# A change to a kernel

A Trainium2 kernel in Tile for eight cores. Each change is traced through the code before it is run; then its result is given, and at the end why.

## The inputs

From the reference program:

~~~python
kernel_name = 'mk_flamingo_gated_d1_seqx_r8_c419df'
~~~

The reference program's inputs, by name, type and shape, before any split over the cores:

~~~text
x: bfloat16 [8, 256, 128]
ctx_1024: bfloat16 [8, 512, 128]
g_xattn: bfloat16 [1]
g_ffn: bfloat16 [1]
L0_xattn_ln_gamma: bfloat16 [128]
L0_xattn_ln_beta: bfloat16 [128]
L0_xattn_w_q: bfloat16 [128, 1024]
L0_xattn_w_kv: bfloat16 [128, 2048]
L0_xattn_w_out: bfloat16 [1024, 128]
L0_xattn_b_out: bfloat16 [128]
L0_xattn_gate: bfloat16 [1]
L0_ffn_gate_w: bfloat16 [128, 8]
L0_ffn_w1: bfloat16 [8, 128, 512]
L0_ffn_w2: bfloat16 [8, 512, 128]
~~~

## The kernel

This version passes the check below.

~~~python
from concourse import bass, mybir
from concourse.libnrt import PhysicalAddress, get_dma_mask_from_physical, logical_to_physical_core_id
_AX = ("core_a", "core_b", "hbm")
F32 = mybir.dt.float32
BF = mybir.dt.bfloat16
ACT = mybir.ActivationFunctionType
ALU = mybir.AluOpType
X = mybir.AxisListType.X
def input_shard_spec():
    return {"x": (_AX, None, None), "ctx_1024": (_AX, None, None)}
def kernel(tc, ins, outs):
    nc = tc.nc
    out = outs[0]
    V, S, G, T = nc.vector, nc.scalar, nc.gpsimd, nc.tensor
    NP = 8
    CAP = 160.0
    with (
        tc.sbuf_pool(name="const", bufs=1) as cp,
        tc.sbuf_pool(name="work", bufs=3) as wp,
        tc.psum_pool(name="ps_s", bufs=2) as pss,
        tc.psum_pool(name="ps_j", bufs=2) as psj,
        tc.psum_pool(name="ps_v", bufs=1) as psv,
        tc.psum_pool(name="ps_o", bufs=1) as pso,
    ):
        S.preload_act_table_set("natural_log_exp_and_others")
        x_sb = cp.tile([128, 2, 128], BF, name="x_sb")
        ctx_sb = cp.tile([128, 4, 128], BF, name="ctx_sb")
        wq = cp.tile([128, 1024], BF, name="wq")
        wkv = cp.tile([128, 2048], BF, name="wkv")
        wo = cp.tile([128, 8, 128], BF, name="wo")
        w1 = cp.tile([128, 8, 512], BF, name="w1")
        w2 = cp.tile([128, 8, 4, 128], BF, name="w2")
        gw = cp.tile([128, 8], BF, name="gw")
        gb = cp.tile([128, 2], BF, name="gb")
        brow = cp.tile([1, 128], BF, name="brow")
        gts = cp.tile([128, 3], BF, name="gts")
        nc.sync.dma_start(out=x_sb[:], in_=ins["x"][0].rearrange("(p q) d -> p q d", q=2))
        nc.scalar.dma_start(out=ctx_sb[:], in_=ins["ctx_1024"][0].rearrange("(p k) d -> p k d", k=4))
        nc.sync.dma_start(out=wkv[:, 0:1024], in_=ins["L0_xattn_w_kv"][:, 0:1024])
        nc.scalar.dma_start(out=wq[:], in_=ins["L0_xattn_w_q"][:, :])
        nc.sync.dma_start(out=wkv[:, 1024:2048], in_=ins["L0_xattn_w_kv"][:, 1024:2048])
        G.dma_start(out=gb[:, 0:1], in_=ins["L0_xattn_ln_gamma"][:].unsqueeze(1))
        G.dma_start(out=gb[:, 1:2], in_=ins["L0_xattn_ln_beta"][:].unsqueeze(1))
        G.dma_start(out=gts[:, 0:1], in_=ins["g_xattn"][:].partition_broadcast(128))
        G.dma_start(out=gts[:, 1:2], in_=ins["L0_xattn_gate"][:].partition_broadcast(128))
        G.dma_start(out=gts[:, 2:3], in_=ins["g_ffn"][:].partition_broadcast(128))
        G.dma_start(out=brow[:], in_=ins["L0_xattn_b_out"][:].unsqueeze(0))
        G.dma_start(out=gw[:], in_=ins["L0_ffn_gate_w"][:, :])
        nc.sync.dma_start(out=wo[:], in_=ins["L0_xattn_w_out"].rearrange("(c p) d -> p c d", p=128))
        nc.sync.dma_start(out=w1[:], in_=ins["L0_ffn_w1"].rearrange("e d f -> d e f"))
        nc.sync.dma_start(out=w2[:], in_=ins["L0_ffn_w2"].rearrange("e (c p) d -> p e c d", p=128))
        ident = cp.tile([128, 128], BF, name="ident")
        identf = cp.tile([128, 128], F32, name="identf")
        tri_i = cp.tile([128, 128], BF, name="tri_i")
        tri_s = cp.tile([128, 128], BF, name="tri_s")
        ones = cp.tile([128, 128], BF, name="ones")
        wgt = cp.tile([128, 2, 8], F32, name="wgt")
        epst = cp.tile([128, 1], F32, name="epst")
        G.memset(ones[:], 1.0)
        G.memset(epst[:], 1e-5)
        G.affine_select(out=ident[:], in_=ones[:], compare_op=ALU.is_equal, fill=0.0, base=0, pattern=[[-1, 128]], channel_multiplier=1)
        G.affine_select(out=tri_i[:], in_=ones[:], compare_op=ALU.is_ge, fill=0.0, base=0, pattern=[[1, 128]], channel_multiplier=-1)
        G.affine_select(out=tri_s[:], in_=ones[:], compare_op=ALU.is_gt, fill=0.0, base=0, pattern=[[1, 128]], channel_multiplier=-1)
        G.tensor_copy(identf[:], ident[:])
        G.iota(wgt[:], pattern=[[0, 2], [-1, 8]], base=8, channel_multiplier=0, allow_small_or_imprecise_dtypes=True)
        every = cp.tile([128, 8, 256], BF, name="every")
        G.memset(every[:], 0.0)
        allc = cp.tile([1, 8, 8], F32, name="allc")
        G.memset(allc[:], 0.0)
        vaug = cp.tile([128, 4, 16, 65], BF, name="vaug")
        V.memset(vaug[:, :, :, 64:65], 1.0)
        pid = nc.partition_id()
        tabd = nc.inline_tensor(_rank_table(), name="rank_table")
        rmask = cp.tile([1, 8, 8], F32, name="rmask")
        G.dma_start(out=rmask[:], in_=tabd[bass.ds(pid, 1), :].rearrange("a (r e) -> a r e", e=8))
        tg = cp.tile([128, 3], F32, name="tg")
        S.activation(tg[:], gts[:], ACT.Exp, scale=2.0)
        V.tensor_scalar_add(tg[:], tg[:], 1.0)
        V.reciprocal(tg[:], tg[:])
        V.tensor_scalar(tg[:], tg[:], -2.0, 1.0, op0=ALU.mult, op1=ALU.add)
        gx = cp.tile([128, 1], F32, name="gx")
        V.tensor_mul(gx[:], tg[:, 0:1], tg[:, 1:2])
        gbf = cp.tile([128, 2], F32, name="gbf")
        V.tensor_copy(gbf[:], gb[:])
        ctxT = cp.tile([128, 512], BF, name="ctxT")
        tp = psj.tile([128, 4, 128], BF, name="tp", tag="pj")
        for k in range(4):
            T.transpose(tp[:, k, :], ctx_sb[:, k, :], ident[:])
        V.tensor_copy(ctxT[:], tp[:].rearrange("p a b -> p (a b)"))
        st = cp.tile([128, 2, 6], F32, name="st")
        mv = cp.tile([128, 2, 2], F32, name="mv")
        r1 = cp.tile([128, 2], F32, name="r1")
        v2 = cp.tile([128, 2], F32, name="v2")
        xh = cp.tile([128, 2, 128], BF, name="xh")
        for q in range(2):
            V.bn_stats(st[:, q, :], x_sb[:, q, :])
            V.bn_aggr(mv[:, q, :], st[:, q, :])
        S.activation(r1[:], mv[:, :, 1], ACT.Ln, bias=epst[:])
        S.activation(r1[:], r1[:], ACT.Exp, scale=-0.5)
        V.tensor_mul(v2[:], r1[:], r1[:])
        V.tensor_mul(v2[:], v2[:], mv[:, :, 1])
        S.activation(v2[:], v2[:], ACT.Ln, bias=epst[:])
        S.activation(v2[:], v2[:], ACT.Exp, scale=-0.5)
        V.tensor_mul(r1[:], r1[:], v2[:])
        for q in range(2):
            V.tensor_scalar(xh[:, q, :], x_sb[:, q, :], mv[:, q, 0:1], r1[:, q:q + 1], op0=ALU.subtract, op1=ALU.mult)
        xT = cp.tile([128, 256], BF, name="xT")
        tx = psj.tile([128, 2, 128], BF, name="tx", tag="pj")
        for q in range(2):
            T.transpose(tx[:, q, :], xh[:, q, :], ident[:])
        V.tensor_scalar(xT[:], tx[:].rearrange("p a b -> p (a b)"), gbf[:, 0:1], gbf[:, 1:2], op0=ALU.mult, op1=ALU.add)
        qT = cp.tile([128, NP, 256], BF, name="qT")
        kT = cp.tile([128, NP, 512], BF, name="kT")
        def proj_qk(p):
            a = psj.tile([128, 512], F32, name="kq", tag="pj")
            T.matmul(a[:], wkv[:, p * 128:(p + 1) * 128], ctxT[:], start=True, stop=True)
            V.tensor_copy(kT[:, p, :], a[:])
            b = psj.tile([128, 256], F32, name="qq", tag="pj")
            T.matmul(b[:], wq[:, p * 128:(p + 1) * 128], xT[:], start=True, stop=True)
            V.tensor_copy(qT[:, p, :], b[:])
        def proj_v(half):
            for k in range(4):
                a = psj.tile([128, 8, 64], F32, name="vv", tag="pj")
                T.matmul(a[:], ctxT[:, k * 128:(k + 1) * 128], wkv[:, 1024 + half * 512:1536 + half * 512], start=True, stop=True)
                V.tensor_copy(vaug[:, k, half * 8:half * 8 + 8, 0:64], a[:])
        op = pso.tile([128, 2, 128], F32, name="op", tag="op")
        for q in range(2):
            T.matmul(op[:, q, :], ones[0:1, :], brow[:], start=(q == 0), stop=False, skip_group_check=True)
        def attn(p):
            pv = psv.tile([128, 2, 2, 65], F32, name="pv", tag="pv")
            for kh in range(2):
                sc = pss.tile([128, 2, 2, 256], F32, name="sc", tag="sc")
                for i in range(2):
                    kc = kh * 2 + i
                    for h in range(2):
                        T.matmul(sc[:, h, i, :], kT[h * 64:h * 64 + 64, p, kc * 128:(kc + 1) * 128], qT[h * 64:h * 64 + 64, p, :], start=True, stop=True)
                pt = wp.tile([128, 2, 2, 256], BF, name="pt", tag="pt")
                S.activation(pt[:], sc[:], ACT.Exp, scale=0.125)
                for i in range(2):
                    kc = kh * 2 + i
                    for h in range(2):
                        for q in range(2):
                            first = kh == 0 and i == 0 and h == 0 and q == 0
                            T.matmul(pv[:, q, h, :], pt[:, h, i, q * 128:(q + 1) * 128], vaug[:, kc, 2 * p + h, :], start=first, stop=(kc == 3), skip_group_check=True)
            rec = wp.tile([128, 2, 2, 1], F32, name="rec", tag="rec")
            V.reciprocal(rec[:], pv[:, :, :, 64:65])
            at = wp.tile([128, 2, 2, 64], BF, name="at", tag="at")
            V.tensor_tensor(at[:], pv[:, :, :, 0:64], rec[:].to_broadcast([128, 2, 2, 64]), op=ALU.mult)
            ta = psj.tile([128, 2, 128], BF, name="ta", tag="pj")
            for q in range(2):
                T.transpose(ta[:, q, :], at[:, q, :, :].rearrange("p h d -> p (h d)"), ident[:])
            aT = wp.tile([128, 2, 128], BF, name="aT", tag="aT")
            V.tensor_copy(aT[:], ta[:])
            for q in range(2):
                T.matmul(op[:, q, :], aT[:, q, :], wo[:, p, :], start=False, stop=(p == NP - 1), skip_group_check=True)
        proj_qk(0)
        proj_v(0)
        for p in range(NP):
            if p + 1 < NP:
                proj_qk(p + 1)
            if p == 2:
                proj_v(1)
            attn(p)
        x2 = cp.tile([128, 2, 128], F32, name="x2")
        V.scalar_tensor_tensor(x2[:], op[:], gx[:], x_sb[:], op0=ALU.mult, op1=ALU.add)
        st2 = cp.tile([128, 2, 6], F32, name="st2")
        mv2 = cp.tile([128, 2, 2], F32, name="mv2")
        r2 = cp.tile([128, 2], F32, name="r2")
        for q in range(2):
            V.bn_stats(st2[:, q, :], x2[:, q, :])
            V.bn_aggr(mv2[:, q, :], st2[:, q, :])
        S.activation(r2[:], mv2[:, :, 1], ACT.Ln, bias=epst[:])
        S.activation(r2[:], r2[:], ACT.Exp, scale=-0.5)
        xn = cp.tile([128, 2, 128], F32, name="xn")
        xnb = cp.tile([128, 2, 128], BF, name="xnb")
        for q in range(2):
            V.tensor_scalar(xn[:, q, :], x2[:, q, :], mv2[:, q, 0:1], r2[:, q:q + 1], op0=ALU.subtract, op1=ALU.mult)
        G.tensor_copy(xnb[:], xn[:])
        gwf = cp.tile([128, 8], F32, name="gwf")
        V.tensor_copy(gwf[:], gw[:])
        tn = psj.tile([128, 2, 128], F32, name="tn", tag="pj")
        for q in range(2):
            T.transpose(tn[:, q, :], xn[:, q, :], identf[:])
        xnT = cp.tile([128, 2, 128], F32, name="xnT")
        V.tensor_copy(xnT[:], tn[:])
        lg = psj.tile([128, 2, 8], F32, name="lg", tag="pj")
        for q in range(2):
            T.matmul(lg[:, q, :], xnT[:, q, :], gwf[:], start=True, stop=True)
        mx = cp.tile([128, 2, 1], F32, name="mx")
        V.reduce_max(mx[:], lg[:], axis=X)
        ls = cp.tile([128, 2, 8], F32, name="ls")
        V.tensor_tensor(ls[:], lg[:], mx[:].to_broadcast([128, 2, 8]), op=ALU.subtract)
        eq = cp.tile([128, 2, 8], F32, name="eq")
        V.scalar_tensor_tensor(eq[:], ls[:], 0.0, wgt[:], op0=ALU.is_ge, op1=ALU.mult)
        m2 = cp.tile([128, 2, 1], F32, name="m2")
        V.reduce_max(m2[:], eq[:], axis=X)
        oh = cp.tile([128, 2, 8], BF, name="oh")
        V.tensor_tensor(oh[:], wgt[:], m2[:].to_broadcast([128, 2, 8]), op=ALU.is_equal)
        pe = cp.tile([128, 2, 8], F32, name="pe")
        S.activation(pe[:], ls[:], ACT.Exp)
        pr = cp.tile([128, 2, 1], F32, name="pr")
        V.reduce_sum(pr[:], pe[:], axis=X)
        V.reciprocal(pr[:], pr[:])
        cn = psj.tile([128, 8], F32, name="cn", tag="pj")
        for q in range(2):
            T.matmul(cn[:], ones[:], oh[:, q, :], start=(q == 0), stop=(q == 1))
        cnt = cp.tile([1, 8], F32, name="cnt")
        V.tensor_copy(cnt[:], cn[0:1, :])
        with tc.collective(replica_groups=[list(range(8))], shared_outs=[allc[:]], sems=1) as cc:
            inc = cc.remote_dma_broadcast_einops(allc[:], cnt[:], remote_sem=cc.sems[0], repeat="R p c -> S p R c")
            cc.wait_inc(cc.sems[0], inc, acquire=[allc[:]])
        dg = cp.tile([128, 2, 8, 128], BF, name="dg")
        for q in range(2):
            V.tensor_tensor(dg[:, q], ident[:].unsqueeze(1).to_broadcast([128, 8, 128]), oh[:, q, :].unsqueeze(2).to_broadcast([128, 8, 128]), op=ALU.mult)
        xe = cp.tile([128, 8, 2, 128], BF, name="xe")
        for g in range(2):
            for q in range(2):
                a = psj.tile([128, 4, 128], F32, name="xm", tag="pj")
                T.matmul(a[:], xnb[:, q, :], dg[:, q, g * 4:g * 4 + 4, :], start=True, stop=True)
                S.copy(xe[:, g * 4:g * 4 + 4, q, :], a[:])
        acc = psv.tile([128, 2, 128], F32, name="acc", tag="pv")
        n = 0
        for e in range(8):
            for ch in range(2):
                h = pss.tile([128, 2, 2, 128], F32, name="h", tag="sc")
                for i in range(2):
                    c = ch * 2 + i
                    T.matmul(h[:, i], w1[:, e, c * 128:(c + 1) * 128], xe[:, e], start=True, stop=True)
                hb = wp.tile([128, 2, 2, 128], BF, name="hb", tag="hb")
                if n % 2 == 0:
                    S.activation(hb[:], h[:], ACT.Relu)
                else:
                    V.tensor_scalar_max(hb[:], h[:], 0.0)
                n += 1
                for i in range(2):
                    c = ch * 2 + i
                    for q in range(2):
                        T.matmul(acc[:, q, :], hb[:, i, q, :], w2[:, e, c, :], start=(e == 0 and c == 0 and q == 0), stop=(e == 7 and c == 3), skip_group_check=True)
        om = cp.tile([1, 8, 8], F32, name="om")
        V.tensor_mul(om[:], allc[:], rmask[:])
        off = cp.tile([1, 8], BF, name="off")
        offl = cp.tile([1, 8], BF, name="offl")
        offf = cp.tile([1, 8], F32, name="offf")
        V.reduce_sum(offf[:], om[:].rearrange("a r e -> a e r"), axis=X)
        V.tensor_copy(off[:], offf[:])
        V.tensor_sub(offl[:], offf[:], off[:])
        cu = psj.tile([128, 2, 8], F32, name="cu", tag="pj")
        for q in range(2):
            T.matmul(cu[:, q, :], ones[0:1, :], off[:], start=(q == 0), stop=False, skip_group_check=True)
            T.matmul(cu[:, q, :], ones[0:1, :], offl[:], start=False, stop=False, skip_group_check=True)
            T.matmul(cu[:, q, :], tri_i[:], oh[:, q, :], start=False, stop=False, skip_group_check=True)
            T.matmul(cu[:, q, :], tri_i[:] if q == 1 else tri_s[:], oh[:, 1 - q, :], start=False, stop=True, skip_group_check=True)
        ps_ = cp.tile([128, 2, 8], F32, name="ps_")
        V.tensor_mul(ps_[:], cu[:], oh[:])
        pos = cp.tile([128, 2, 1], F32, name="pos")
        V.reduce_sum(pos[:], ps_[:], axis=X)
        wt = cp.tile([128, 2], F32, name="wt")
        V.scalar_tensor_tensor(wt[:], pos[:, :, 0], CAP, pr[:, :, 0], op0=ALU.is_le, op1=ALU.mult)
        V.tensor_scalar_mul(wt[:], wt[:], tg[:, 2:3])
        y = cp.tile([128, 2, 128], BF, name="y")
        for q in range(2):
            V.scalar_tensor_tensor(y[:, q, :], acc[:, q, :], wt[:, q:q + 1], x2[:, q, :], op0=ALU.mult, op1=ALU.add)
        yf = y[:].rearrange("p q d -> p (q d)")
        with tc.collective(replica_groups=[list(range(8))], shared_outs=[every[:]], sems=1) as cc:
            for arm in tc.SwitchCoreId([mybir.EngineType.Pool], n=128):
                r = arm.logical % 8
                dst = logical_to_physical_core_id(arm.logical - r)
                pa = PhysicalAddress.from_phys(dst)
                mask = get_dma_mask_from_physical(int(arm) % 128, dst)
                cc.remote_dma(every[:, r, :], yf, remote_sem=cc.sems[0], pid=pa.pnc, routing_id=pa.rid, dma_engine_mask=mask)
                if r == 0:
                    total = 0
                    for rr in range(8):
                        src = logical_to_physical_core_id(arm.logical + rr)
                        total += bin(get_dma_mask_from_physical(src, dst)).count("1")
                    cc.wait_inc(cc.sems[0], total, acquire=[every[:]])
        nc.sync.dma_start(out=out[:, :, :].rearrange("r (p q) d -> p r (q d)", q=2), in_=every[:])
def _rank_table():
    import numpy as np
    t = np.zeros((8, 64), np.float32)
    for r in range(8):
        t[r, : r * 8] = 1.0
    return t
~~~

## The check

Each version is built for the chip and then run in the instruction-level simulator with its race detector on. The run must end, and the outputs must be finite and agree with the reference within bounds. A version can fail by a data race, a semaphore race, a deadlock, NaN or inf, wrong values, a read of memory that it has not written, or a refusal by the build. The simulator fills memory that was never written with NaN and refuses most reads of bytes that still belong to an earlier tile. Tile gives a tile its slot at its first write; tiles of one tag take their slots in the order in which the code first writes them, while other ready work may be reordered; a deadlock over slots is found when the kernel is built.

## Change 1, to the kernel above

~~~diff
--- before.py
+++ after.py
@@ -1,10 +1,13 @@
+import math
 from concourse import bass, mybir
 from concourse.libnrt import PhysicalAddress, get_dma_mask_from_physical, logical_to_physical_core_id
 _AX = ("core_a", "core_b", "hbm")
 F32 = mybir.dt.float32
 BF = mybir.dt.bfloat16
+I32 = mybir.dt.int32
 ACT = mybir.ActivationFunctionType
 ALU = mybir.AluOpType
+ENG = mybir.EngineType
 X = mybir.AxisListType.X
 def input_shard_spec():
     return {"x": (_AX, None, None), "ctx_1024": (_AX, None, None)}
@@ -14,19 +17,21 @@
     V, S, G, T = nc.vector, nc.scalar, nc.gpsimd, nc.tensor
     NP = 8
     CAP = 160.0
+    EPS = 1e-5
     with (
         tc.sbuf_pool(name="const", bufs=1) as cp,
         tc.sbuf_pool(name="work", bufs=3) as wp,
         tc.psum_pool(name="ps_s", bufs=2) as pss,
-        tc.psum_pool(name="ps_j", bufs=2) as psj,
-        tc.psum_pool(name="ps_v", bufs=1) as psv,
+        tc.psum_pool(name="ps_j", bufs=3) as psj,
         tc.psum_pool(name="ps_o", bufs=1) as pso,
+        tc.manual_schedule(engines={ENG.PE, ENG.Activation, ENG.DVE}),
     ):
         S.preload_act_table_set("natural_log_exp_and_others")
         x_sb = cp.tile([128, 2, 128], BF, name="x_sb")
         ctx_sb = cp.tile([128, 4, 128], BF, name="ctx_sb")
         wq = cp.tile([128, 1024], BF, name="wq")
-        wkv = cp.tile([128, 2048], BF, name="wkv")
+        wk = cp.tile([128, 1024], BF, name="wk")
+        wv = cp.tile([128, 1024], BF, name="wv")
         wo = cp.tile([128, 8, 128], BF, name="wo")
         w1 = cp.tile([128, 8, 512], BF, name="w1")
         w2 = cp.tile([128, 8, 4, 128], BF, name="w2")
@@ -36,156 +41,252 @@
         gts = cp.tile([128, 3], BF, name="gts")
         nc.sync.dma_start(out=x_sb[:], in_=ins["x"][0].rearrange("(p q) d -> p q d", q=2))
         nc.scalar.dma_start(out=ctx_sb[:], in_=ins["ctx_1024"][0].rearrange("(p k) d -> p k d", k=4))
-        nc.sync.dma_start(out=wkv[:, 0:1024], in_=ins["L0_xattn_w_kv"][:, 0:1024])
-        nc.scalar.dma_start(out=wq[:], in_=ins["L0_xattn_w_q"][:, :])
-        nc.sync.dma_start(out=wkv[:, 1024:2048], in_=ins["L0_xattn_w_kv"][:, 1024:2048])
-        G.dma_start(out=gb[:, 0:1], in_=ins["L0_xattn_ln_gamma"][:].unsqueeze(1))
-        G.dma_start(out=gb[:, 1:2], in_=ins["L0_xattn_ln_beta"][:].unsqueeze(1))
+        nc.sync.dma_start(out=wk[:], in_=ins["L0_xattn_w_kv"][:, 0:1024])
+        nc.scalar.dma_start(out=gb[:, 0:1], in_=ins["L0_xattn_ln_gamma"][:].unsqueeze(1))
+        nc.scalar.dma_start(out=gb[:, 1:2], in_=ins["L0_xattn_ln_beta"][:].unsqueeze(1))
+        nc.sync.dma_start(out=wq[:], in_=ins["L0_xattn_w_q"][:, :])
+        nc.sync.dma_start(out=wv[:], in_=ins["L0_xattn_w_kv"][:, 1024:2048])
+        nc.sync.dma_start(out=wo[:], in_=ins["L0_xattn_w_out"].rearrange("(c p) d -> p c d", p=128))
+        nc.sync.dma_start(out=w1[:], in_=ins["L0_ffn_w1"].rearrange("e d f -> d e f"))
+        nc.sync.dma_start(out=w2[:], in_=ins["L0_ffn_w2"].rearrange("e (p c) d -> p e c d", c=4))
+        ident = cp.tile([128, 128], BF, name="ident")
+        tri_i = cp.tile([128, 128], BF, name="tri_i")
+        tri_s = cp.tile([128, 128], BF, name="tri_s")
+        ones = cp.tile([128, 128], BF, name="ones")
+        warm = cp.tile([128, 512], BF, name="warm")
+        wgt = cp.tile([128, 2, 8], F32, name="wgt")
+        eps2 = cp.tile([128, 1], F32, name="eps2")
+        eps16 = cp.tile([128, 1], F32, name="eps16")
+        every = cp.tile([128, 8, 256], BF, name="every")
+        allc = cp.tile([1, 8, 8], F32, name="allc")
+        rmask = cp.tile([1, 8, 8], F32, name="rmask")
+        vaug = cp.tile([128, 4, 16, 66], BF, name="vaug")
+        V.memset(ones[:], 1.0)
+        V.memset(warm[:], 0.0)
+        V.memset(eps2[:], EPS * EPS)
+        V.memset(eps16[:], EPS * 16384.0)
+        V.memset(vaug[:, :, :, 64:65], 1.0)
+        G.affine_select(out=ident[:], in_=ones[:], compare_op=ALU.is_equal, fill=0.0, base=0, pattern=[[-1, 128]], channel_multiplier=1)
         G.dma_start(out=gts[:, 0:1], in_=ins["g_xattn"][:].partition_broadcast(128))
         G.dma_start(out=gts[:, 1:2], in_=ins["L0_xattn_gate"][:].partition_broadcast(128))
         G.dma_start(out=gts[:, 2:3], in_=ins["g_ffn"][:].partition_broadcast(128))
         G.dma_start(out=brow[:], in_=ins["L0_xattn_b_out"][:].unsqueeze(0))
         G.dma_start(out=gw[:], in_=ins["L0_ffn_gate_w"][:, :])
-        nc.sync.dma_start(out=wo[:], in_=ins["L0_xattn_w_out"].rearrange("(c p) d -> p c d", p=128))
-        nc.sync.dma_start(out=w1[:], in_=ins["L0_ffn_w1"].rearrange("e d f -> d e f"))
-        nc.sync.dma_start(out=w2[:], in_=ins["L0_ffn_w2"].rearrange("e (c p) d -> p e c d", p=128))
-        ident = cp.tile([128, 128], BF, name="ident")
-        identf = cp.tile([128, 128], F32, name="identf")
-        tri_i = cp.tile([128, 128], BF, name="tri_i")
-        tri_s = cp.tile([128, 128], BF, name="tri_s")
-        ones = cp.tile([128, 128], BF, name="ones")
-        wgt = cp.tile([128, 2, 8], F32, name="wgt")
-        epst = cp.tile([128, 1], F32, name="epst")
-        G.memset(ones[:], 1.0)
-        G.memset(epst[:], 1e-5)
-        G.affine_select(out=ident[:], in_=ones[:], compare_op=ALU.is_equal, fill=0.0, base=0, pattern=[[-1, 128]], channel_multiplier=1)
+        pid = nc.partition_id()
+        tabd = nc.inline_tensor(_rank_table(), name="rank_table")
+        G.dma_start(out=rmask[:], in_=tabd[bass.ds(pid, 1), :].rearrange("a (r e) -> a r e", e=8))
         G.affine_select(out=tri_i[:], in_=ones[:], compare_op=ALU.is_ge, fill=0.0, base=0, pattern=[[1, 128]], channel_multiplier=-1)
         G.affine_select(out=tri_s[:], in_=ones[:], compare_op=ALU.is_gt, fill=0.0, base=0, pattern=[[1, 128]], channel_multiplier=-1)
-        G.tensor_copy(identf[:], ident[:])
         G.iota(wgt[:], pattern=[[0, 2], [-1, 8]], base=8, channel_multiplier=0, allow_small_or_imprecise_dtypes=True)
-        every = cp.tile([128, 8, 256], BF, name="every")
+        G.memset(allc[:], 0.0)
         G.memset(every[:], 0.0)
-        allc = cp.tile([1, 8, 8], F32, name="allc")
-        G.memset(allc[:], 0.0)
-        vaug = cp.tile([128, 4, 16, 65], BF, name="vaug")
-        V.memset(vaug[:, :, :, 64:65], 1.0)
-        pid = nc.partition_id()
-        tabd = nc.inline_tensor(_rank_table(), name="rank_table")
-        rmask = cp.tile([1, 8, 8], F32, name="rmask")
-        G.dma_start(out=rmask[:], in_=tabd[bass.ds(pid, 1), :].rearrange("a (r e) -> a r e", e=8))
-        tg = cp.tile([128, 3], F32, name="tg")
-        S.activation(tg[:], gts[:], ACT.Exp, scale=2.0)
-        V.tensor_scalar_add(tg[:], tg[:], 1.0)
-        V.reciprocal(tg[:], tg[:])
-        V.tensor_scalar(tg[:], tg[:], -2.0, 1.0, op0=ALU.mult, op1=ALU.add)
-        gx = cp.tile([128, 1], F32, name="gx")
-        V.tensor_mul(gx[:], tg[:, 0:1], tg[:, 1:2])
-        gbf = cp.tile([128, 2], F32, name="gbf")
-        V.tensor_copy(gbf[:], gb[:])
+        wt_ps = psj.tile([128, 512], F32, name="wt_ps", tag="pj")
+        for i in range(5):
+            T.matmul(wt_ps[:], ones[:], warm[:], start=True, stop=True)
         ctxT = cp.tile([128, 512], BF, name="ctxT")
         tp = psj.tile([128, 4, 128], BF, name="tp", tag="pj")
         for k in range(4):
             T.transpose(tp[:, k, :], ctx_sb[:, k, :], ident[:])
-        V.tensor_copy(ctxT[:], tp[:].rearrange("p a b -> p (a b)"))
         st = cp.tile([128, 2, 6], F32, name="st")
         mv = cp.tile([128, 2, 2], F32, name="mv")
         r1 = cp.tile([128, 2], F32, name="r1")
-        v2 = cp.tile([128, 2], F32, name="v2")
         xh = cp.tile([128, 2, 128], BF, name="xh")
         for q in range(2):
             V.bn_stats(st[:, q, :], x_sb[:, q, :])
+        for q in range(2):
             V.bn_aggr(mv[:, q, :], st[:, q, :])
-        S.activation(r1[:], mv[:, :, 1], ACT.Ln, bias=epst[:])
+        S.activation(r1[:], mv[:, :, 1], ACT.Ln, bias=eps2[:], scale=1.0 + EPS)
         S.activation(r1[:], r1[:], ACT.Exp, scale=-0.5)
-        V.tensor_mul(v2[:], r1[:], r1[:])
-        V.tensor_mul(v2[:], v2[:], mv[:, :, 1])
-        S.activation(v2[:], v2[:], ACT.Ln, bias=epst[:])
-        S.activation(v2[:], v2[:], ACT.Exp, scale=-0.5)
-        V.tensor_mul(r1[:], r1[:], v2[:])
+        gbf = cp.tile([128, 2], F32, name="gbf")
+        V.tensor_copy(ctxT[:], tp[:].rearrange("p a b -> p (a b)"))
         for q in range(2):
             V.tensor_scalar(xh[:, q, :], x_sb[:, q, :], mv[:, q, 0:1], r1[:, q:q + 1], op0=ALU.subtract, op1=ALU.mult)
+        V.tensor_copy(gbf[:], gb[:])
         xT = cp.tile([128, 256], BF, name="xT")
+        qT = cp.tile([128, NP, 256], BF, name="qT")
+        kT = cp.tile([128, NP, 512], BF, name="kT")
+        def proj_k(p, ev=None):
+            a = psj.tile([128, 512], F32, name="kq", tag="pj")
+            T.matmul(a[:], wk[:, p * 128:(p + 1) * 128], ctxT[:], start=True, stop=True)
+            (ev or V.tensor_copy)(kT[:, p, :], a[:])
+        def proj_q(p, ev=None):
+            b = psj.tile([128, 2, 256], F32, name="qq", tag="pj")
+            for i in range(2):
+                T.matmul(b[:, i], wq[:, (p + i) * 128:(p + i + 1) * 128], xT[:], start=True, stop=True)
+            (ev or V.tensor_copy)(qT[:, p:p + 2, :], b[:])
+        def proj_v(half, k, ev=None):
+            a = psj.tile([128, 8, 64], F32, name="vv", tag="pj")
+            T.matmul(a[:], ctxT[:, k * 128:(k + 1) * 128], wv[:, half * 512:half * 512 + 512], start=True, stop=True)
+            (ev or V.tensor_copy)(vaug[:, k, half * 8:half * 8 + 8, 0:64], a[:])
+        proj_k(0)
         tx = psj.tile([128, 2, 128], BF, name="tx", tag="pj")
         for q in range(2):
             T.transpose(tx[:, q, :], xh[:, q, :], ident[:])
         V.tensor_scalar(xT[:], tx[:].rearrange("p a b -> p (a b)"), gbf[:, 0:1], gbf[:, 1:2], op0=ALU.mult, op1=ALU.add)
-        qT = cp.tile([128, NP, 256], BF, name="qT")
-        kT = cp.tile([128, NP, 512], BF, name="kT")
-        def proj_qk(p):
-            a = psj.tile([128, 512], F32, name="kq", tag="pj")
-            T.matmul(a[:], wkv[:, p * 128:(p + 1) * 128], ctxT[:], start=True, stop=True)
-            V.tensor_copy(kT[:, p, :], a[:])
-            b = psj.tile([128, 256], F32, name="qq", tag="pj")
-            T.matmul(b[:], wq[:, p * 128:(p + 1) * 128], xT[:], start=True, stop=True)
-            V.tensor_copy(qT[:, p, :], b[:])
-        def proj_v(half):
-            for k in range(4):
-                a = psj.tile([128, 8, 64], F32, name="vv", tag="pj")
-                T.matmul(a[:], ctxT[:, k * 128:(k + 1) * 128], wkv[:, 1024 + half * 512:1536 + half * 512], start=True, stop=True)
-                V.tensor_copy(vaug[:, k, half * 8:half * 8 + 8, 0:64], a[:])
+        proj_q(0, S.copy)
         op = pso.tile([128, 2, 128], F32, name="op", tag="op")
-        for q in range(2):
-            T.matmul(op[:, q, :], ones[0:1, :], brow[:], start=(q == 0), stop=False, skip_group_check=True)
-        def attn(p):
-            pv = psv.tile([128, 2, 2, 65], F32, name="pv", tag="pv")
-            for kh in range(2):
-                sc = pss.tile([128, 2, 2, 256], F32, name="sc", tag="sc")
-                for i in range(2):
-                    kc = kh * 2 + i
-                    for h in range(2):
-                        T.matmul(sc[:, h, i, :], kT[h * 64:h * 64 + 64, p, kc * 128:(kc + 1) * 128], qT[h * 64:h * 64 + 64, p, :], start=True, stop=True)
-                pt = wp.tile([128, 2, 2, 256], BF, name="pt", tag="pt")
-                S.activation(pt[:], sc[:], ACT.Exp, scale=0.125)
-                for i in range(2):
-                    kc = kh * 2 + i
-                    for h in range(2):
-                        for q in range(2):
-                            first = kh == 0 and i == 0 and h == 0 and q == 0
-                            T.matmul(pv[:, q, h, :], pt[:, h, i, q * 128:(q + 1) * 128], vaug[:, kc, 2 * p + h, :], start=first, stop=(kc == 3), skip_group_check=True)
-            rec = wp.tile([128, 2, 2, 1], F32, name="rec", tag="rec")
-            V.reciprocal(rec[:], pv[:, :, :, 64:65])
-            at = wp.tile([128, 2, 2, 64], BF, name="at", tag="at")
-            V.tensor_tensor(at[:], pv[:, :, :, 0:64], rec[:].to_broadcast([128, 2, 2, 64]), op=ALU.mult)
+        recall = cp.tile([128, NP, 2, 2, 1], F32, name="recall")
+        pts, pvs, ats = {}, {}, {}
+        def scores(p, kh):
+            sc = pss.tile([128, 2, 2, 256], F32, name="sc", tag="sc")
+            for i in range(2):
+                kc = kh * 2 + i
+                for h in range(2):
+                    T.matmul(sc[:, h, i, :], kT[h * 64:h * 64 + 64, p, kc * 128:(kc + 1) * 128], qT[h * 64:h * 64 + 64, p, :], start=True, stop=True)
+            pt = wp.tile([128, 2, 2, 256], BF, name="pt", tag="pt")
+            S.activation(pt[:], sc[:], ACT.Exp, scale=0.125)
+            pts[p, kh] = pt
+        def pvmm(p, kh):
+            if kh == 0:
+                pvs[p] = psj.tile([128, 2, 2, 65], F32, name="pv", tag="pj")
+            pv, pt = pvs[p], pts[p, kh]
+            for i in range(2):
+                kc = kh * 2 + i
+                for h in range(2):
+                    for q in range(2):
+                        first = kh == 0 and i == 0 and h == 0 and q == 0
+                        T.matmul(pv[:, q, h, :], pt[:, h, i, q * 128:(q + 1) * 128], vaug[:, kc, 2 * p + h, 0:65], start=first, stop=(kc == 3), skip_group_check=True)
+            if kh == 1:
+                V.reciprocal(recall[:, p], pv[:, :, :, 64:65])
+                at = wp.tile([128, 2, 2, 64], BF, name="at", tag="at")
+                V.tensor_tensor(at[:], pv[:, :, :, 0:64], recall[:, p].to_broadcast([128, 2, 2, 64]), op=ALU.mult)
+                ats[p] = at
+        def outp(p):
+            at = ats[p]
             ta = psj.tile([128, 2, 128], BF, name="ta", tag="pj")
             for q in range(2):
                 T.transpose(ta[:, q, :], at[:, q, :, :].rearrange("p h d -> p (h d)"), ident[:])
             aT = wp.tile([128, 2, 128], BF, name="aT", tag="aT")
             V.tensor_copy(aT[:], ta[:])
+            ats[p] = aT
+        def outmm(p):
+            if p == 0:
+                for q in range(2):
+                    T.matmul(op[:, q, :], ones[0:1, :], brow[:], start=(q == 0), stop=False, skip_group_check=True)
+            aT = ats[p]
             for q in range(2):
                 T.matmul(op[:, q, :], aT[:, q, :], wo[:, p, :], start=False, stop=(p == NP - 1), skip_group_check=True)
-        proj_qk(0)
-        proj_v(0)
+        scores(0, 0)
+        proj_k(1)
+        scores(0, 1)
+        proj_v(0, 0)
+        proj_v(0, 1)
+        extra = {
+            (0, 0): [lambda: proj_v(0, 2), lambda: proj_v(0, 3)],
+            (0, 1): [lambda: proj_k(2)],
+            (1, 0): [lambda: proj_q(2)],
+            (1, 1): [lambda: proj_k(3)],
+            (2, 0): [lambda: proj_v(1, 0)],
+            (2, 1): [lambda: proj_k(4)],
+            (3, 0): [lambda: proj_q(4), lambda: proj_v(1, 1)],
+            (3, 1): [lambda: proj_v(1, 2)],
+            (4, 0): [lambda: proj_v(1, 3)],
+            (4, 1): [lambda: proj_k(5)],
+            (5, 0): [lambda: proj_q(6)],
+            (5, 1): [lambda: proj_k(6)],
+            (6, 0): [lambda: proj_k(7)],
+        }
         for p in range(NP):
+            pvmm(p, 0)
             if p + 1 < NP:
-                proj_qk(p + 1)
-            if p == 2:
-                proj_v(1)
-            attn(p)
+                scores(p + 1, 0)
+            if p > 0:
+                outp(p - 1)
+            for f in extra.get((p, 0), []):
+                f()
+            pvmm(p, 1)
+            if p + 1 < NP:
+                scores(p + 1, 1)
+            for f in extra.get((p, 1), []):
+                f()
+            if p == 3:
+                tg = cp.tile([128, 3], F32, name="tg")
+                S.activation(tg[:], gts[:], ACT.Exp, scale=2.0)
+                V.tensor_scalar_add(tg[:], tg[:], 1.0)
+                V.reciprocal(tg[:], tg[:])
+                V.tensor_scalar(tg[:], tg[:], -2.0, 1.0, op0=ALU.mult, op1=ALU.add)
+                gx = cp.tile([128, 1], F32, name="gx")
+                V.tensor_mul(gx[:], tg[:, 0:1], tg[:, 1:2])
+            if p > 0:
+                outmm(p - 1)
+        outp(NP - 1)
+        outmm(NP - 1)
+        g1 = cp.tile([128, NP * 4], F32, name="g1")
+        g2 = cp.tile([128, NP * 4], F32, name="g2")
+        good = cp.tile([128, 1], F32, name="good")
+        goodb = cp.tile([128, 1], BF, name="goodb")
+        ngood = cp.tile([1, 1], I32, name="ngood")
+        rcf = recall[:].rearrange("p a b c d -> p (a b c d)")
+        V.tensor_scalar(g1[:], rcf, 1e-30, None, op0=ALU.is_ge)
+        V.scalar_tensor_tensor(g2[:], rcf, 1e30, g1[:], op0=ALU.is_le, op1=ALU.mult, accum_out=good[:])
+        G.tensor_copy(goodb[:], good[:])
+        gp = psj.tile([1, 1], F32, name="gp", tag="pj")
+        T.matmul(gp[:], goodb[:], ones[:, 0:1], start=True, stop=True)
+        S.copy(ngood[:], gp[:])
         x2 = cp.tile([128, 2, 128], F32, name="x2")
-        V.scalar_tensor_tensor(x2[:], op[:], gx[:], x_sb[:], op0=ALU.mult, op1=ALU.add)
+        sm = cp.tile([128, 2], F32, name="sm")
+        xcb = cp.tile([128, 2, 128], BF, name="xcb")
+        xcT = cp.tile([128, 2, 128], BF, name="xcT")
+        def post(src):
+            for q in range(2):
+                V.scalar_tensor_tensor(x2[:, q, :], src[:, q, :], gx[:], x_sb[:, q, :], op0=ALU.mult, op1=ALU.add, accum_out=sm[:, q:q + 1])
+            for q in range(2):
+                V.tensor_scalar(xcb[:, q, :], x2[:, q, :], 128.0, sm[:, q:q + 1], op0=ALU.mult, op1=ALU.subtract)
+            tn = psj.tile([128, 2, 128], BF, name="tn", tag="pj")
+            for q in range(2):
+                T.transpose(tn[:, q, :], xcb[:, q, :], ident[:])
+            V.tensor_copy(xcT[:], tn[:])
+        post(op)
+        flag = nc.values_load(ngood[:], min_val=0, max_val=128 * NP * 4)
+        with tc.If(flag < 128 * NP * 4):
+            _exact_attention(tc, nc, cp, pss, psj, NP, qT, kT, vaug, wo, brow, ones, ident, post)
         st2 = cp.tile([128, 2, 6], F32, name="st2")
         mv2 = cp.tile([128, 2, 2], F32, name="mv2")
         r2 = cp.tile([128, 2], F32, name="r2")
-        for q in range(2):
-            V.bn_stats(st2[:, q, :], x2[:, q, :])
-            V.bn_aggr(mv2[:, q, :], st2[:, q, :])
-        S.activation(r2[:], mv2[:, :, 1], ACT.Ln, bias=epst[:])
-        S.activation(r2[:], r2[:], ACT.Exp, scale=-0.5)
-        xn = cp.tile([128, 2, 128], F32, name="xn")
-        xnb = cp.tile([128, 2, 128], BF, name="xnb")
-        for q in range(2):
-            V.tensor_scalar(xn[:, q, :], x2[:, q, :], mv2[:, q, 0:1], r2[:, q:q + 1], op0=ALU.subtract, op1=ALU.mult)
-        G.tensor_copy(xnb[:], xn[:])
-        gwf = cp.tile([128, 8], F32, name="gwf")
-        V.tensor_copy(gwf[:], gw[:])
-        tn = psj.tile([128, 2, 128], F32, name="tn", tag="pj")
-        for q in range(2):
-            T.transpose(tn[:, q, :], xn[:, q, :], identf[:])
-        xnT = cp.tile([128, 2, 128], F32, name="xnT")
-        V.tensor_copy(xnT[:], tn[:])
+        xcf = cp.tile([128, 2, 128], F32, name="xcf")
+        xl = cp.tile([128, 2, 128], BF, name="xl")
+        xlT = cp.tile([128, 2, 128], BF, name="xlT")
+        hps, hbs, yps = {}, {}, {}
+        def ffn1(e):
+            h = pss.tile([128, 4, 256], F32, name="h", tag="sc")
+            hb = wp.tile([128, 4, 256], BF, name="hb", tag="hb")
+            for c in range(4):
+                T.matmul(h[:, c, :], w1[:, e, c::4], xcT[:].rearrange("p a b -> p (a b)"), start=True, stop=True)
+            S.activation(hb[:, 0:2], h[:, 0:2], ACT.Relu)
+            V.tensor_scalar_max(hb[:, 2:4], h[:, 2:4], 0.0)
+            hbs[e] = hb
+        def ffn2(e):
+            yp = psj.tile([128, 2, 128], F32, name="yp", tag="pj")
+            hb = hbs[e]
+            n = 0
+            for c in range(4):
+                for q in range(2):
+                    T.matmul(yp[:, q, :], hb[:, c, q * 128:(q + 1) * 128], w2[:, e, c, :], start=(n == 0), stop=(c == 3), skip_group_check=True)
+                    n += 1
+            yps[e] = yp
+        yacc = cp.tile([128, 2, 128], F32, name="yacc")
+        ohf = cp.tile([128, 2, 8], F32, name="ohf")
+        oh = cp.tile([128, 2, 8], BF, name="oh")
+        def comb(e):
+            yp = yps[e]
+            for q in range(2):
+                if e == 0:
+                    V.tensor_scalar(yacc[:, q, :], yp[:, q, :], ohf[:, q, e:e + 1], None, op0=ALU.mult)
+                else:
+                    V.scalar_tensor_tensor(yacc[:, q, :], yp[:, q, :], ohf[:, q, e:e + 1], yacc[:, q, :], op0=ALU.mult, op1=ALU.add)
+        for q in range(2):
+            V.tensor_scalar(xcf[:, q, :], x2[:, q, :], 128.0, sm[:, q:q + 1], op0=ALU.mult, op1=ALU.subtract)
+        V.tensor_tensor(xl[:], xcf[:], xcb[:], op=ALU.subtract)
+        ffn1(0)
+        tl = psj.tile([128, 2, 128], BF, name="tl", tag="pj")
+        for q in range(2):
+            T.transpose(tl[:, q, :], xl[:, q, :], ident[:])
+        V.tensor_copy(xlT[:], tl[:])
         lg = psj.tile([128, 2, 8], F32, name="lg", tag="pj")
-        for q in range(2):
-            T.matmul(lg[:, q, :], xnT[:, q, :], gwf[:], start=True, stop=True)
+        ffn1(1)
+        for q in range(2):
+            T.matmul(lg[:, q, :], xcT[:, q, :], gw[:], start=(q == 0), stop=False, skip_group_check=True)
+            T.matmul(lg[:, q, :], xlT[:, q, :], gw[:], start=False, stop=(q == 1), skip_group_check=True)
         mx = cp.tile([128, 2, 1], F32, name="mx")
         V.reduce_max(mx[:], lg[:], axis=X)
         ls = cp.tile([128, 2, 8], F32, name="ls")
@@ -194,14 +295,10 @@
         V.scalar_tensor_tensor(eq[:], ls[:], 0.0, wgt[:], op0=ALU.is_ge, op1=ALU.mult)
         m2 = cp.tile([128, 2, 1], F32, name="m2")
         V.reduce_max(m2[:], eq[:], axis=X)
-        oh = cp.tile([128, 2, 8], BF, name="oh")
         V.tensor_tensor(oh[:], wgt[:], m2[:].to_broadcast([128, 2, 8]), op=ALU.is_equal)
-        pe = cp.tile([128, 2, 8], F32, name="pe")
-        S.activation(pe[:], ls[:], ACT.Exp)
-        pr = cp.tile([128, 2, 1], F32, name="pr")
-        V.reduce_sum(pr[:], pe[:], axis=X)
-        V.reciprocal(pr[:], pr[:])
+        V.tensor_copy(ohf[:], oh[:])
         cn = psj.tile([128, 8], F32, name="cn", tag="pj")
+        ffn2(0)
         for q in range(2):
             T.matmul(cn[:], ones[:], oh[:, q, :], start=(q == 0), stop=(q == 1))
         cnt = cp.tile([1, 8], F32, name="cnt")
@@ -209,41 +306,33 @@
         with tc.collective(replica_groups=[list(range(8))], shared_outs=[allc[:]], sems=1) as cc:
             inc = cc.remote_dma_broadcast_einops(allc[:], cnt[:], remote_sem=cc.sems[0], repeat="R p c -> S p R c")
             cc.wait_inc(cc.sems[0], inc, acquire=[allc[:]])
-        dg = cp.tile([128, 2, 8, 128], BF, name="dg")
-        for q in range(2):
-            V.tensor_tensor(dg[:, q], ident[:].unsqueeze(1).to_broadcast([128, 8, 128]), oh[:, q, :].unsqueeze(2).to_broadcast([128, 8, 128]), op=ALU.mult)
-        xe = cp.tile([128, 8, 2, 128], BF, name="xe")
-        for g in range(2):
-            for q in range(2):
-                a = psj.tile([128, 4, 128], F32, name="xm", tag="pj")
-                T.matmul(a[:], xnb[:, q, :], dg[:, q, g * 4:g * 4 + 4, :], start=True, stop=True)
-                S.copy(xe[:, g * 4:g * 4 + 4, q, :], a[:])
-        acc = psv.tile([128, 2, 128], F32, name="acc", tag="pv")
-        n = 0
-        for e in range(8):
-            for ch in range(2):
-                h = pss.tile([128, 2, 2, 128], F32, name="h", tag="sc")
-                for i in range(2):
-                    c = ch * 2 + i
-                    T.matmul(h[:, i], w1[:, e, c * 128:(c + 1) * 128], xe[:, e], start=True, stop=True)
-                hb = wp.tile([128, 2, 2, 128], BF, name="hb", tag="hb")
-                if n % 2 == 0:
-                    S.activation(hb[:], h[:], ACT.Relu)
-                else:
-                    V.tensor_scalar_max(hb[:], h[:], 0.0)
-                n += 1
-                for i in range(2):
-                    c = ch * 2 + i
-                    for q in range(2):
-                        T.matmul(acc[:, q, :], hb[:, i, q, :], w2[:, e, c, :], start=(e == 0 and c == 0 and q == 0), stop=(e == 7 and c == 3), skip_group_check=True)
-        om = cp.tile([1, 8, 8], F32, name="om")
-        V.tensor_mul(om[:], allc[:], rmask[:])
-        off = cp.tile([1, 8], BF, name="off")
-        offl = cp.tile([1, 8], BF, name="offl")
-        offf = cp.tile([1, 8], F32, name="offf")
-        V.reduce_sum(offf[:], om[:].rearrange("a r e -> a e r"), axis=X)
-        V.tensor_copy(off[:], offf[:])
-        V.tensor_sub(offl[:], offf[:], off[:])
+        for q in range(2):
+            V.bn_stats(st2[:, q, :], x2[:, q, :])
+        for q in range(2):
+            V.bn_aggr(mv2[:, q, :], st2[:, q, :])
+        S.activation(r2[:], mv2[:, :, 1], ACT.Ln, bias=eps16[:], scale=16384.0)
+        S.activation(r2[:], r2[:], ACT.Exp, scale=-0.5)
+        pe = cp.tile([128, 2, 8], F32, name="pe")
+        pr = cp.tile([128, 2], F32, name="pr")
+        for q in range(2):
+            S.activation(pe[:, q], ls[:, q], ACT.Exp, scale=r2[:, q:q + 1], accum_out=pr[:, q:q + 1])
+        for e in range(2, 8):
+            ffn1(e)
+            comb(e - 2)
+            ffn2(e - 1)
+            if e == 3:
+                V.reciprocal(pr[:], pr[:])
+                V.tensor_mul(pr[:], pr[:], r2[:])
+                V.tensor_scalar_mul(pr[:], pr[:], tg[:, 2:3])
+            if e == 6:
+                om = cp.tile([1, 8, 8], F32, name="om")
+                V.tensor_mul(om[:], allc[:], rmask[:])
+                off = cp.tile([1, 8], BF, name="off")
+                offl = cp.tile([1, 8], BF, name="offl")
+                offf = cp.tile([1, 8], F32, name="offf")
+                V.reduce_sum(offf[:], om[:].rearrange("a r e -> a e r"), axis=X)
+                V.tensor_copy(off[:], offf[:])
+                V.tensor_sub(offl[:], offf[:], off[:])
         cu = psj.tile([128, 2, 8], F32, name="cu", tag="pj")
         for q in range(2):
             T.matmul(cu[:, q, :], ones[0:1, :], off[:], start=(q == 0), stop=False, skip_group_check=True)
@@ -251,15 +340,17 @@
             T.matmul(cu[:, q, :], tri_i[:], oh[:, q, :], start=False, stop=False, skip_group_check=True)
             T.matmul(cu[:, q, :], tri_i[:] if q == 1 else tri_s[:], oh[:, 1 - q, :], start=False, stop=True, skip_group_check=True)
         ps_ = cp.tile([128, 2, 8], F32, name="ps_")
-        V.tensor_mul(ps_[:], cu[:], oh[:])
         pos = cp.tile([128, 2, 1], F32, name="pos")
+        wt = cp.tile([128, 2], F32, name="wt")
+        comb(6)
+        V.tensor_mul(ps_[:], cu[:], ohf[:])
         V.reduce_sum(pos[:], ps_[:], axis=X)
-        wt = cp.tile([128, 2], F32, name="wt")
-        V.scalar_tensor_tensor(wt[:], pos[:, :, 0], CAP, pr[:, :, 0], op0=ALU.is_le, op1=ALU.mult)
-        V.tensor_scalar_mul(wt[:], wt[:], tg[:, 2:3])
+        V.scalar_tensor_tensor(wt[:], pos[:, :, 0], CAP, pr[:], op0=ALU.is_le, op1=ALU.mult)
+        ffn2(7)
+        comb(7)
         y = cp.tile([128, 2, 128], BF, name="y")
         for q in range(2):
-            V.scalar_tensor_tensor(y[:, q, :], acc[:, q, :], wt[:, q:q + 1], x2[:, q, :], op0=ALU.mult, op1=ALU.add)
+            V.scalar_tensor_tensor(y[:, q, :], yacc[:, q, :], wt[:, q:q + 1], x2[:, q, :], op0=ALU.mult, op1=ALU.add)
         yf = y[:].rearrange("p q d -> p (q d)")
         with tc.collective(replica_groups=[list(range(8))], shared_outs=[every[:]], sems=1) as cc:
             for arm in tc.SwitchCoreId([mybir.EngineType.Pool], n=128):
@@ -275,6 +366,54 @@
                         total += bin(get_dma_mask_from_physical(src, dst)).count("1")
                     cc.wait_inc(cc.sems[0], total, acquire=[every[:]])
         nc.sync.dma_start(out=out[:, :, :].rearrange("r (p q) d -> p r (q d)", q=2), in_=every[:])
+def _exact_attention(tc, nc, cp, pss, psj, NP, qT, kT, vaug, wo, brow, ones, ident, post):
+    V, S, T = nc.vector, nc.scalar, nc.tensor
+    kp = cp.tile([128, 512], BF, name="f_kp")
+    qp = cp.tile([128, 256], BF, name="f_qp")
+    vp = cp.tile([128, 4, 2, 66], BF, name="f_vp")
+    wop = cp.tile([128, 128], BF, name="f_wop")
+    acc = cp.tile([128, 2, 128], F32, name="f_acc")
+    at = cp.tile([128, 2, 2, 64], BF, name="f_at")
+    aT = cp.tile([128, 2, 128], BF, name="f_aT")
+    mx = cp.tile([128, 1], F32, name="f_mx")
+    rl = cp.tile([128, 1], F32, name="f_rl")
+    pf = cp.tile([128, 4, 128], BF, name="f_pf")
+    pT = cp.tile([128, 4, 128], BF, name="f_pT")
+    b = psj.tile([128, 2, 128], F32, name="f_b", tag="pj")
+    for q in range(2):
+        T.matmul(b[:, q, :], ones[0:1, :], brow[:], start=True, stop=True)
+    V.tensor_copy(acc[:], b[:])
+    with tc.For_i(0, NP) as i:
+        V.tensor_copy(kp[:], kT[:, bass.ds(i, 1), :].rearrange("p a b -> p (a b)"))
+        V.tensor_copy(qp[:], qT[:, bass.ds(i, 1), :].rearrange("p a b -> p (a b)"))
+        V.tensor_copy(vp[:], vaug[:, :, bass.ds(i * 2, 2), :])
+        V.tensor_copy(wop[:], wo[:, bass.ds(i, 1), :].rearrange("p a b -> p (a b)"))
+        for q in range(2):
+            for h in range(2):
+                hs = slice(h * 64, h * 64 + 64)
+                sc = pss.tile([128, 512], F32, name="f_sc", tag="sc")
+                T.matmul(sc[:], qp[hs, q * 128:(q + 1) * 128], kp[hs, :], start=True, stop=True)
+                V.reduce_max(mx[:], sc[:], axis=X)
+                V.tensor_scalar_mul(mx[:], mx[:], -0.125)
+                S.activation(pf[:].rearrange("p a b -> p (a b)"), sc[:], ACT.Exp, bias=mx[:], scale=0.125)
+                tp = psj.tile([128, 4, 128], BF, name="f_tp", tag="pj")
+                for k in range(4):
+                    T.transpose(tp[:, k, :], pf[:, k, :], ident[:])
+                V.tensor_copy(pT[:], tp[:])
+                pv = psj.tile([128, 65], F32, name="f_pv", tag="pj")
+                for k in range(4):
+                    T.matmul(pv[:], pT[:, k, :], vp[:, k, h, 0:65], start=(k == 0), stop=(k == 3))
+                V.reciprocal(rl[:], pv[:, 64:65])
+                V.tensor_scalar(at[:, q, h, :], pv[:, 0:64], rl[:], None, op0=ALU.mult)
+        ta = psj.tile([128, 2, 128], BF, name="f_ta", tag="pj")
+        for q in range(2):
+            T.transpose(ta[:, q, :], at[:, q, :, :].rearrange("p h d -> p (h d)"), ident[:])
+        V.tensor_copy(aT[:], ta[:])
+        o = psj.tile([128, 2, 128], F32, name="f_o", tag="pj")
+        for q in range(2):
+            T.matmul(o[:, q, :], aT[:, q, :], wop[:], start=True, stop=True)
+        V.tensor_add(acc[:], acc[:], o[:])
+    post(acc)
 def _rank_table():
     import numpy as np
     t = np.zeros((8, 64), np.float32)
~~~

### Trace

1. The diff, hunk by hunk.
 - Header: `math`, `I32`, `ENG`, `EPS`.
 - Pools: `ps_j` goes to 3 slots, `ps_v` is removed, and `tc.manual_schedule` covers PE, Activation and DVE.
 - Loads: `wkv` is split into `wk` and `wv`; `w2` is viewed as `(p c)`; `gb` moves to the scalar queue.
 - Constants: memsets go to DVE; `vaug` rows widen to 66; `warm`, `eps2` and `eps16` are new.
 - Prologue: warm-up matmuls, and both norms of `x` folded into one Ln/Exp.
 - Projections: split into `proj_k`, `proj_q` (two column blocks of `qT` at once) and `proj_v`.
 - Attention: split into `scores`, `pvmm`, `outp`, `outmm`, with the table `extra`.
 - New: a count of good reciprocals, `values_load`, an `If` with `_exact_attention`, and `post`.
 - FFN: runs on `xcT` for every expert, with `comb` selecting. The gate takes high and low bf16 parts. The tail uses `yacc`.

2. PSUM space. `sc` is 2·2·256·4 = 4096 bytes, two banks, in two slots: four banks. `ps_j` takes three and `op` one. The total is eight, which is exactly PSUM. `h` is [128, 4, 256] F32, also 4096 bytes, and each matmul of 256 columns stays in one bank. It fits.

3. Prologue. Does `w2` in `(p c)` agree with `w1[:, e, c::4]`? Column block c of `w1` yields hidden units 4p + c, and `w2[:, e, c, :]` holds row 4p + c. They agree. The stride is an ordinary element step.

4. `vaug` column 65 is never written. Is it read? `pvmm` uses `0:65`, so not on the main path. The fallback's `V.tensor_copy(vp[:], vaug[:, :, bass.ds(i * 2, 2), :])` copies all 66 columns, the unwritten one included, whenever the branch runs. Kept for later.

5. Now the attention order, since manual scheduling keeps program order on PE. Who writes `qT` and `kT` before each `scores` reads them?
 Before the loop: `proj_k(0)`, `proj_q(0, S.copy)`, `proj_k(1)`. So `kT` blocks 0 and 1 and `qT` blocks 0 and 1 (`qT[:, p:p + 2, :]` with p = 0) are written.
 Trip p = 0: `pvmm(0,0)`, `scores(1,0)` (reads `qT` 1, `kT` 1: written), extras `proj_v(0,2)` and `proj_v(0,3)`, `pvmm(0,1)`, `scores(1,1)`, extra `proj_k(2)`.
 Trip p = 1: `pvmm(1,0)`, then `scores(p + 1, 0)` = `scores(2,0)`. It reads `kT[.., 2, ..]`, written by `proj_k(2)` one trip earlier, and `qT[h * 64:h * 64 + 64, 2, :]`. The writer of `qT` block 2 is `proj_q(2)`, in `extra[(1, 0)]`. That loop, `for f in extra.get((p, 0), [])`, stands after `scores(p + 1, 0)` and after `outp(p - 1)`.
 So the read of `qT` block 2 comes before its only writer, in the code's own order.

6. Could Tile repair this by moving `proj_q(2)` ahead? Dependencies follow the access history: with the read traced first, the later `V.tensor_copy` into `qT[:, 2:4, :]` is a write after a read and must wait for it. PE also keeps program order. Nothing can bring the write forward. No other line writes `qT` 2; `qT` is a `const` tile with no memset.

7. Is this a single slip? Trip p = 3: `scores(4,0)` reads `qT` 4, but `proj_q(4)` is in `extra[(3, 0)]`, after it. Trip p = 4: `scores(5,0)` reads `kT` 5, but `proj_k(5)` is in `extra[(4, 1)]`, later still. Trip p = 5: `qT` 6 and `kT` 6 are both late. Trip p = 6: `kT` 7 is late, from `extra[(6, 0)]`. Blocks 3 and 4 of `kT` come in time, from `(1, 1)` and `(2, 1)`.

8. `vaug` in the same way: heads 8 and up are first read by `pvmm(4,0)`, chunks 0 and 1, from `(2, 0)` and `(3, 0)`; chunk 2 comes from `(3, 1)` and chunk 3 from `(4, 0)`, before `pvmm(4,1)`. These are in time.

9. Slots of `pj`. In trip 3 the tiles are `pv(3)`, `ta(2)`, `qq`, `vv` before `pvmm(3,1)` releases `pv`. Four tiles, three slots. `ta(2)` is released by the copy into `aT` on DVE, which does not wait on `pv(3)`, so a freed slot serves the fourth. In the FFN, `yp(0)`, `cn`, `yp(1)` make three, and `comb(e - 2)` comes before `ffn2(e - 1)`. No cycle is visible.

10. What do the unwritten reads become? The bytes of `qT` block 2 hold NaN in the simulator. The matmul into `sc` takes them as its moving operand, so the scores, `pt`, `pv` and `recall` of pair 2 would be NaN. Then `is_ge` and `is_le` would presumably give 0, `good` would fall short of 1024·4 in total, and the `If` would run `_exact_attention`. By then all of `qT` and `kT` is written, so the fallback could rebuild `x2` with finite numbers. That rescue would need the simulator to let a read of never-written bytes pass. The fallback would itself read the unwritten column 65 of `vaug` (step 4).

11. The tail. `lg` closes both groups in one bank with a single start at q = 0; the q = 1 columns find clear bits and overwrite, which the Trainium skill's PSUM page allows for disjoint columns. `flag` comes from `ngood`, written by `S.copy` from fp32 into int32. `ls` is scaled by 128 and `pe` uses `r2` of the scaled variance, with `EPS * 16384.0` matching 128². `pr` likewise carries `r2` for `yacc`.

12. Weighing. The certain fault, on every schedule, is `scores(2,0)` in trip 1 reading `qT` block 2 before any write. It is met before any result of it could show as NaN further on, and before the fallback can act. The forecast is a stop on a read of unwritten memory. NaN on the way is the nearest alternative name for the same event, and a quiet rescue by the fallback is the small remaining chance of a pass.

Verdict before the run: it reads memory that it has not written, or goes out of bounds (chance of passing: 5 in 100).

### Result

The version read memory that it had not written, or went out of bounds.

~~~text
concourse.bass_interp.WorkerFailure: Worker process crashed during simulation: 1 (exit code 1), 2 (exit code 1), 3 (exit code 1), 4 (exit code 1), 5 (exit code 1), 6 (exit code 1), 7 (exit code 1), 8 (exit code 1)
Worker 1 raised RuntimeError: Attempt to read data for sbuf tensor qT_198 (id: 37) accessed memory that's uninitialized
(The other workers' errors are in this exception's `raised`, and on stderr.)
~~~

## Trying a fix

Steps 5 and 7 found it: `qT_198` in the message is `qT`, whose block 2 `scores(2,0)` reads before `proj_q(2)`. Every projection must be traced a trip before its first `scores`; the table `extra` supplies that. Step 4's unwritten `vaug` column 65 is mended too.

~~~diff
--- before.py
+++ after.py
@@ -66,5 +66,5 @@
         V.memset(eps2[:], EPS * EPS)
         V.memset(eps16[:], EPS * 16384.0)
-        V.memset(vaug[:, :, :, 64:65], 1.0)
+        V.memset(vaug[:, :, :, 64:66], 1.0)
         G.affine_select(out=ident[:], in_=ones[:], compare_op=ALU.is_equal, fill=0.0, base=0, pattern=[[-1, 128]], channel_multiplier=1)
         G.dma_start(out=gts[:, 0:1], in_=ins["g_xattn"][:].partition_broadcast(128))
@@ -174,16 +174,14 @@
         extra = {
             (0, 0): [lambda: proj_v(0, 2), lambda: proj_v(0, 3)],
-            (0, 1): [lambda: proj_k(2)],
-            (1, 0): [lambda: proj_q(2)],
+            (0, 1): [lambda: proj_k(2), lambda: proj_q(2)],
+            (1, 0): [lambda: proj_v(1, 0)],
             (1, 1): [lambda: proj_k(3)],
-            (2, 0): [lambda: proj_v(1, 0)],
+            (2, 0): [lambda: proj_q(4)],
             (2, 1): [lambda: proj_k(4)],
-            (3, 0): [lambda: proj_q(4), lambda: proj_v(1, 1)],
-            (3, 1): [lambda: proj_v(1, 2)],
+            (3, 0): [lambda: proj_v(1, 1)],
+            (3, 1): [lambda: proj_k(5), lambda: proj_v(1, 2)],
             (4, 0): [lambda: proj_v(1, 3)],
-            (4, 1): [lambda: proj_k(5)],
-            (5, 0): [lambda: proj_q(6)],
-            (5, 1): [lambda: proj_k(6)],
-            (6, 0): [lambda: proj_k(7)],
+            (4, 1): [lambda: proj_q(6), lambda: proj_k(6)],
+            (5, 0): [lambda: proj_k(7)],
         }
         for p in range(NP):
~~~

Each block of `qT` and `kT` is now written at least one trip before the trip whose `scores` reads it, and all of `vaug` before its `pvmm`. While a `pv` is open, at most two other `pj` tiles are first written, so three slots suffice. PSUM stays at eight banks. The remaining risk is a second fault in the parts never reached: the `If`, the gate or the tail, which steps 9 and 11 found sound. Chance of passing: 82 in 100.

The patched version passed the check.

The run confirms that the moved entries of `extra` and the wider memset pass together; it was not run on a chip. The order is cured and no part given up. Moving the `extra` loop ahead of `scores(p + 1, 0)` alone would leave `kT` 5 and 6 late. "Every projection must be traced a trip before its first `scores`" is false: `scores` never reads `vaug`, and a writer placed ahead of the read in the same trip would serve as well. "Each block" is false: block 0 is read before the loop. That steps 9 and 11 found the `If` sound is too broad: step 11 looks only at where `flag` comes from, and no step traces the body of `_exact_attention` beyond its read of `vaug`.

## Why change 1 failed

The deciding rule is the message's: most reads of an SBUF tensor's uninitialized bytes are refused, as this one of `qT` was. That block 2 is the one met is likely, as the first such read in code order. Before the change, `proj_qk(p + 1)` stood ahead of `attn(p)`, and `attn` read only block p, so each block was written before its first read.

By the code, a chip would be harmed: scores for the late pairs would be formed from stale SBUF bytes. The reciprocal count catches only extreme values, so finite stale data would likely not trigger the fallback (not run).

The trace in hindsight. Step 5 decided it, and step 6 closed the way out. Step 1 is too broad in "memsets go to DVE": `G.memset(allc[:], 0.0)` and `G.memset(every[:], 0.0)` stay on GpSimd, which does not bear on the fault. Step 11's "closes both groups" is false of the flags: with `stop=(q == 1)` no matmul into the q = 0 columns of `lg` carries a stop. This does not bear on the fault either; the Trainium skill's PSUM page says that the last-matmul flag has no observable effect on hardware.

Step 10's number stands: the code's threshold `128 * NP * 4` is 128·8·4 = 4096, and 1024·4 is 4096 too.

Step 9's "`yp(0)`, `cn`, `yp(1)` make three" is an upper count: the copy of `cn` into `cnt` and `comb(0)` both come before `ffn2(1)` in code order. It leaves out `lg`, also a `pj` tile, whose last read writes `ls`; `cn` needs `oh`, which is computed from `ls`, so `lg` has been read before `cn` is first written. The failing version's build reached the simulator, and the patched version passed, so neither has a deadlock over slots.

The first result settles step 10's doubt whether the read would be let pass: it was refused. The patched version writes column 65 of `vaug`, so step 4's unwritten read is gone from the code. No printed line shows whether the fallback branch ran.

To carry over. When a software pipeline issues a consumer for p + 1 ahead of a table of deferred producers, list for each block of the tile the trip and the position of its writer and of its first read, and check that the writer comes first.
